# Macaron block: attention between two half-weighted feed-forward stages

A Trainium2 kernel in raw Bass, and a series of changes to it. Each change is traced through the code, then its result is given.

The kernel keeps `x` in SBUF, runs a feed-forward stage, an attention stage over all heads and a second feed-forward stage, and stores the sum to `out_d`. It is written as one instruction list per engine: sync and scalar queues move data, the tensor engine multiplies and transposes into the eight banks of `ps`, and the scalar, vector and Pool engines do activations, normalisation and residual adds. Work goes by batch, by pairs of batches (`unit_batches`) and by attention head (`slot`). Every dependency between engines is a named semaphore with an explicit count, and dependent steps on the vector and Pool engines are chained by `Link`, which increments a semaphore and waits for it.

## The inputs

The reference program's inputs, by name, type and shape:

~~~text
L0_attn_x: float32 [8, 512, 128]
L0_attn_Q: float32 [16, 64, 128]
L0_attn_K: float32 [16, 64, 128]
L0_attn_VO: float32 [16, 128, 128]
L0_ffn_qweights: int32 [6, 128, 128]
L0_ffn_scales: float32 [6, 128, 8]
L0_ffn_biases: float32 [6, 128]
L0_ffn_lora_a: float32 [6, 32, 128]
L0_ffn_lora_b: float32 [6, 128, 32]
L0_ffn_ln_gamma: float32 [3, 128]
L0_ffn_ln_beta: float32 [3, 128]
~~~

## The kernel

This version passes the check below. Parts that the changes do not touch are left out, as marked.

~~~python
import concourse.bass as bass
from concourse import mybir
from contextlib import ExitStack
F32 = mybir.dt.float32
F16 = mybir.dt.float16
BF16 = mybir.dt.bfloat16
I32 = mybir.dt.int32
ALU = mybir.AluOpType
ACT = mybir.ActivationFunctionType
AX = mybir.AxisListType
def macaron(nc, x_d, q_d, k_d, vo_d, qw_d, sc_d, bias_d, la_d, lb_d, gam_d, bet_d, out_d):
    B, T, D = x_d.shape
    H = vo_d.shape[0]
    R = q_d.shape[1] // H
    NL = qw_d.shape[1]
    NB = NL // 2
    G = sc_d.shape[0]
    LR = la_d.shape[0]
    TT = T // 128
    NT = B * TT
    SG = B // 2
    NH = B * H
    RW = D + 1
    UNITS = B // 2
    STEPS = NB * UNITS
    NTOP = 3
    LN_EPS = 1e-5
    MAGIC = float(0x5F3759DF)
    EXPONENT = 0x7F800000
    ONE_BITS2 = float(254 << 23)
    QK_TOP = 2.0 ** -4
    VO_CLAMP = 2.0 ** 14
    ROOT, MIDDLE = 0.6123724579811096, 2.041241407394409
    ctx = ExitStack()
    with ctx:
        def sb(name, shape, dt=F32):
            return ctx.enter_context(nc.sbuf_tensor(name, shape, dt))
        def sem(name):
            return ctx.enter_context(nc.semaphore(name))
# ... lines 40 to 42 left out
        mean_mat = sb("mean_mat", [128, 128])
        qw = sb("qw", [128, NL, D], I32)
        scl = sb("scl", [128, NL, D])
        la = sb("la", [LR, NL, D])
        lb = sb("lb", [LR, NL, D])
        wt = sb("wt", [128, NL, D])
        w_rest = sb("w_rest", [128, NL - 2, D])
        wmean = sb("wmean", [128, NL])
        bias = sb("bias", [128, NL])
        bias_c = sb("bias_c", [128, NB + 1])
        gam = sb("gam", [128, NB])
        bet = sb("bet", [128, NB])
        qk32 = sb("qk32", [128, 2, H * R])
        vo32 = sb("vo32", [128, H, D])
        vo_last = sb("vo_last", [128, H, D])
        w_hi = sb("w_hi", [128, 2, H * R], F16)
        w_lo = sb("w_lo", [128, 2, H * R], F16)
        vo_hi = sb("vo_hi", [128, H, RW + 1], F16)
        vo_lo = sb("vo_lo", [128, H, D], F16)
        vo_amax = sb("vo_amax", [128, 4])
        amax = sb("amax", [128, 4])
        pow2 = sb("pow2", [128, 4])
        inv2 = sb("inv2", [128, 4])
        top = sb("top", [NTOP, 4])
        top_diag = sb("top_diag", [NTOP, 4])
        exp_scale = sb("exp_scale", [128, 1])
        xn_hi = sb("xn_hi", [128, NT, D], F16)
        xn_lo = sb("xn_lo", [128, NT, D], F16)
        xt_hi = sb("xt_hi", [128, B, T], F16)
        xt_lo = sb("xt_lo", [128, B, T], F16)
        stats = sb("stats", [128, NT, 6])
        mv = sb("mv", [128, NT, 2])
# ... lines 75 to 97 left out
        RING = 4
# ... lines 99 to 104 left out
        M_ROW = slice(R, R + 32)
# ... lines 106 to 112 left out
        ps = ctx.enter_context(nc.psum_tensor("ps", [128, 8, 512], F32))
        BANKS = [[5, 4, 0, 1, 2, 3, 6, 7], [0, 1, 2, 3, 5, 4, 6, 7]]
# ... lines 115 to 211 left out
        HPB = H
        SLOTS = range(2, NH)
        PARTS = 6
        def two(k):
            return [k, k + 1]
# ... lines 217 to 223 left out
        def ffn_slots(m):
            k = 16 * (m + 1) + 3
            return {"stats": two(k), "means": [k + 2], "newton": list(range(k + 3, k + 9)), "apply": two(k + 9),
                    "turn": two(k + 11)}
        AHEAD = {"attn": {n: attn_slots(n) for n in range(1, B)}, "ffn": {m: ffn_slots(m) for m in range(B - 1)}}
        MEANS = sorted((AHEAD[kind][b]["means"][0], kind, b) for kind in AHEAD for b in AHEAD[kind])
        def nth_mean(kind, b):
            return [key[1:] for key in MEANS].index((kind, b)) + 1
        def late_at(k, kind, what):
            return [(b, part) for b, slots in AHEAD[kind].items() for part, at_slot in enumerate(slots[what])
                    if at_slot == k]
        def half_tiles(b, h):
            return slice(b * TT + 2 * h, b * TT + 2 * h + 2)
        def half_cols(h):
            return slice(256 * h, 256 * h + 256)
        def half_of(bank_ps, h):
            return bank_ps[:, half_cols(h)].rearrange("p (a t) -> p a t", a=2)
        V_IN = [0, 4, 6]
        A_IN = [1, 2, 3, 5, 7]
        def wait_xhat0(eng, b):
            if b in V_IN:
                eng.wait_ge(xhat_v, V_IN.index(b) + 1)
            else:
                eng.wait_ge(xhat_a, A_IN.index(b) + 1)
        def wait_attn_xhat(eng, n, h):
            if n == 0 and h == 0:
                eng.wait_ge(xhat_v, len(V_IN) + 1)
            else:
                eng.wait_ge(xat_a, 2 * n + h)
        def bf16_top(t):
            return t[:, :].bitcast(BF16).rearrange("p (c h) -> p c h", h=2)[:, :, 1]
        def unit_batches(i):
            return [(c, 2 * (i % UNITS) + c) for c in range(2)]
        def at(f, i, c):
            return (f * STEPS + i) * 2 + c + 1
        def load_scales(eng, g, layers, done):
            rows = 128 // G
            eng.dma_start(scl[rows * g:rows * g + rows, layers, :],
                          sc_d[g][layers, :].partition_broadcast(rows)).then_inc(done, 16)
        class Link:
            def __init__(self, chain=vch):
                self.chain = chain
                self.base, self.n = 0, 0
            def __call__(self, eng, ins):
                self.n += 1
                ins.then_inc(self.chain, 1)
                eng.wait_ge(self.chain, self.base + self.n)
        @block.sync
        def _(sp):
            xv = x_d.rearrange("b (n p) d -> p (b n) d", p=128)
            def load_x(b):
                sp.dma_start(x[:, b * TT:(b + 1) * TT, :], xv[:, b * TT:(b + 1) * TT, :]).then_inc(x_in[b], 16)
            for b in range(SG):
                load_x(b)
            for g in range(G // 2, G):
                load_scales(sp, g, slice(0, 2), w_first_in)
            for b in range(SG, B):
                load_x(b)
            sp.dma_start(qw[:, 2:NL, :], qw_d[:, 2:NL, :]).then_inc(w_rest_in, 16)
            for g in range(G):
                load_scales(sp, g, slice(2, NL), w_rest_in)
            sp.dma_start(gam[:, :], gam_d).then_inc(gb_in, 16)
            sp.dma_start(bet[:, :], bet_d).then_inc(gb_in, 16)
            sp.dma_start(qk32[:, 0, :], q_d).then_inc(a_in, 16)
            sp.dma_start(qk32[:, 1, :], k_d).then_inc(a_in, 16)
            sp.dma_start(vo32[:, :, :], vo_d.rearrange("h d e -> d h e")).then_inc(a_in, 16)
            sp.dma_start(vo_last[:, :, :], vo_d[:, D - 1, :].partition_broadcast(128)).then_inc(a_in, 16)
            def spread(ready, ring, buf):
                def q_halves(e):
                    half = slice(64 * e, 64 * e + 64)
                    sp.dma_start(head_ops[0:64, ring + e, 0, :], pair_ops[half, buf, 0, :]).then_inc(spread_done[buf][e], 16)
                    sp.dma_start(head_ops[64:128, ring + e, 0, :], pair_ops[half, buf, 0, :]).then_inc(spread_done[buf][e], 16)
                def k_halves(e):
                    half = slice(64 * e, 64 * e + 64)
                    sp.dma_start(head_ops[0:64, ring + e, 2:4, :],
                                 pair_ops[half, buf, 2:3, :].to_broadcast([64, 2, T])).then_inc(spread_done[buf][e], 16)
                def lows(e):
                    half = slice(64 * e, 64 * e + 64)
                    sp.dma_start(head_ops[64:128, ring + e, 2, :], pair_ops[half, buf, 3, :]).then_inc(spread_done[buf][e], 16)
                    sp.dma_start(head_ops[0:64, ring + e, 1, :], pair_ops[half, buf, 1, :]).then_inc(spread_done[buf][e], 16)
                sp.wait_ge(qh_ready, ready)
                q_halves(0)
                sp.wait_ge(kh_ready, ready)
                k_halves(0)
                sp.wait_ge(ql_ready, ready)
                sp.wait_ge(kl_ready, ready)
                lows(0)
                q_halves(1)
                k_halves(1)
                lows(1)
            sp.wait_ge(prep_p, 8)
            spread(1, 0, 0)
            spread(2, 2, 1)
            with sp.Fori(0, NH // 4 - 1) as i:
                used = [sp.to_reg(8 * i + 4 * (j + 1)) for j in range(2)]
                ready = [sp.to_reg(2 * i + (j + 3)) for j in range(2)]
                for j in range(2):
                    sp.wait_ge(s_done, used[j])
                    spread(ready[j], 2 * j, j)
            ov = out_d.rearrange("b (n p) d -> p (b n) d", p=128)
            for b in range(B - 1):
                sp.wait_ge(x1_ready, B + b + 1)
                sp.dma_start(ov[:, b * TT:(b + 1) * TT, :], x[:, b * TT:(b + 1) * TT, :]).then_inc(out_sem, 16)
            rows = half_tiles(B - 1, 0)
            sp.wait_ge(x_half, 1)
            sp.dma_start(ov[:, rows, :], x[:, rows, :]).then_inc(out_sem, 16)
            sp.wait_ge(out_sem, 16 * (B + 1))
        @block.gpsimd
        def _(pool):
            pool.memset(ident[:, :], 0.0).then_inc(prep_p, 1)
            pool.memset(mean_mat[:, :], 1.0 / D).then_inc(consts, 1)
            pool.memset(ones_b[:, :], 1.0)
            pool.memset(bias_rows[:, :, :], 0.0).then_inc(bias_clear, 1)
            pool.wait_ge(prep_p, 1)
            pool.affine_select(out=ident[:, :], in_=ident[:, :], compare_op=ALU.not_equal, fill=1.0,
                               base=0, pattern=[[-1, 128]], channel_multiplier=1).then_inc(consts, 1)
            pool.memset(xn_hi[:, :, D - 1:D], 1.0).then_inc(prep_p, 1)
            pool.memset(xn_lo[:, :, D - 1:D], 0.0).then_inc(prep_p, 1)
            pool.memset(mcol[:, :, :, :, :], 0.0).then_inc(prep_p, 1)
            pool.wait_ge(prep_p, 4)
            pool.memset(head_ops[64:128, :, 1, :], 0.0).then_inc(prep_p, 1)
            plink = Link(pch)
            def cubic(y, v, t, u):
                plink(pool, pool.tensor_tensor(t, y, y, ALU.mult))
                plink(pool, pool.tensor_tensor(u, t, v, ALU.mult))
                plink(pool, pool.tensor_scalar(t, u, 0.375, -1.25, ALU.mult, ALU.add))
                plink(pool, pool.tensor_tensor(t, t, u, ALU.mult))
                plink(pool, pool.tensor_scalar(t, t, 1.0, 1.875, ALU.mult, ALU.add))
                return pool.tensor_tensor(y, y, t, ALU.mult)
            def newton(f, i):
                y, v = u_rstd[:, i % UNITS, :], u_var[:, i % UNITS, :]
                if f * STEPS + i:
                    pool.wait_ge(rstd_ready, f * STEPS + i)
                pool.wait_ge(seed_ready, f * STEPS + i + 1)
                plink(pool, pool.tensor_tensor(u_t[:, :], y, y, ALU.mult))
                plink(pool, pool.tensor_tensor(u_u[:, :], u_t[:, :], v, ALU.mult))
                plink(pool, pool.tensor_scalar(u_t[:, :], u_u[:, :], -0.5, 1.5, ALU.mult, ALU.add))
                plink(pool, pool.tensor_tensor(y, y, u_t[:, :], ALU.mult))
                cubic(y, v, u_t[:, :], u_u[:, :]).then_inc(rstd_ready, 1)
            def fold_last(h):
                pool.tensor_tensor(vo32[:, h:h + 2, :], vo32[:, h:h + 2, :], vo_last[:, h:h + 2, :],
                                   ALU.subtract).then_inc(vo_folded, 1)
            def weight_low(n):
                pool.wait_ge(prep_a, 2 + n)
                pool.tensor_tensor(w_lo[:, n, :], qk32[:, n, :], w_hi[:, n, :], ALU.subtract).then_inc(prep_p, 1)
            def vo_low(h):
                heads = slice(h * H // 2, (h + 1) * H // 2)
                pool.wait_ge(prep_a, 4 + h)
                pool.tensor_tensor(vo_lo[:, heads, :], vo32[:, heads, :], vo_hi[:, heads, 0:D],
                                   ALU.subtract).then_inc(prep_p, 1)
            def xn_low(b, h):
                tiles = half_tiles(b, h)
                pool.wait_ge(xnh_ready, 2 * b + h + 1)
                pool.tensor_tensor(xn_lo[:, tiles, 0:D - 1], xhat[:, tiles, 0:D - 1], xn_hi[:, tiles, 0:D - 1],
                                   ALU.subtract).then_inc(xnl_ready, 1)
            def late_newton(kind, b, part):
                tiles = slice(b * TT, (b + 1) * TT)
# ... lines 381 to 399 left out
            def scale_weights(dst, layers):
                plink(pool, pool.tensor_scalar(dst, qw[:, layers, :], 1.0 / 7.5, -1.0, ALU.mult, ALU.add))
                return pool.tensor_tensor(dst, dst, scl[:, layers, :], ALU.mult)
            def clear_heads(part):
                pool.wait_ge(rstd_ready, part + 5)
                if part == 0:
                    pool.memset(head_ops[64:128, :, 3, :], 0.0).then_inc(prep_p, 1)
                else:
                    pool.memset(head_ops[64:65, 2 * part - 2:2 * part, 3, :], 1.0).then_inc(prep_p, 1)
                pool.wait_ge(prep_p, 6 + part)
            def middle_norm():
                summed, plain, tiles = slice(2 * TT, 3 * TT), slice(3 * TT, 4 * TT), slice(2 * TT, 4 * TT)
                v, y, r, u = var[:, tiles], rstd[:, tiles], rs_t[:, tiles], rs_u[:, tiles]
                pool.wait_ge(sums_done, 2)
                plink(pool, pool.tensor_scalar(var[:, summed], mv[:, summed, 1], 1.0 / D, LN_EPS, ALU.mult, ALU.add))
                pool.wait_ge(means_in, 1)
                plink(pool, pool.tensor_scalar(var[:, plain], mv[:, plain, 1], 1.0, LN_EPS, ALU.mult, ALU.add))
                plink(pool, pool.tensor_scalar(y.bitcast(I32), v.bitcast(I32), -0.5, MAGIC, ALU.mult, ALU.add))
                plink(pool, pool.tensor_tensor(r, y, y, ALU.mult))
                plink(pool, pool.tensor_tensor(u, r, v, ALU.mult))
                plink(pool, pool.tensor_scalar(r, u, -0.5, 1.5, ALU.mult, ALU.add))
                plink(pool, pool.tensor_tensor(y, y, r, ALU.mult))
                plink(pool, cubic(y, v, r, u))
                plink(pool, pool.tensor_tensor(u, mv[:, tiles, 0], y, ALU.mult))
                pool.tensor_scalar(shift[:, tiles], u, -1.0, None, ALU.mult).then_inc(middle_ready, 1)
            pool.wait_ge(prep_p, 5)
            pool.wait_ge(w_first_in, 16 * (G + 1))
            scale_weights(wt[:, 0:2, :], slice(0, 2)).then_inc(first_scaled, 1)
            middle_norm()
            pool.wait_ge(w_rest_in, 16 * (G + 1))
            scale_weights(w_rest[:, :, :], slice(2, NL)).then_inc(rest_scaled, 1)
            for i in range(STEPS):
                newton(0, i)
                if i == 1:
                    pool.wait_ge(a_in, 16 * 4)
                if i in (1, 2, 3):
                    for h in range(0 if i == 1 else 4 * i, 4 * i + 4, 2):
                        fold_last(h)
                if i in (4, 5, 6):
                    clear_heads(i - 4)
                if i in (9, 10):
                    weight_low(i - 9)
            pool.wait_ge(xhat_v, len(V_IN) + 1)
            vo_low(0)
            vo_low(1)
            xn_low(0, 0)
            xn_low(0, 1)
            def add_half(c):
# ... lines 448 to 450 left out
                rows = x[:, b * TT:(b + 1) * TT, :]
                pool.tensor_tensor(rows, rows, o_sb[:, c, :, :], ALU.add).then_inc(x1_ready, 1)
            add_half(0)
            add_half(1)
# ... lines 455 to 459 left out
            def add_out(k):
# ... lines 461 to 464 left out
                rows = x[:, b * TT:(b + 1) * TT, :]
                pool.tensor_tensor(rows, rows, o_sb[:, k % 2, :, :], ALU.add).then_inc(x_added, 1)
            def late(k):
                for kind in ("attn", "ffn"):
# ... lines 469 to 487 left out
        def _(act):
# ... lines 489 to 497 left out
            def pre(b):
                act.wait_ge(pre_t, b + 1)
                nc.scalar.activation(hT[:, b, :], bank[0][b], ACT.Copy).then_inc(h0_ready, 1)
            def pre_half(b, h, src):
                act.wait_ge(pre_t, 3 * B if b == B - 1 else B + 2 * b + h + 1)
                dst = hT[:, b, half_cols(h)].rearrange("p (a t) -> p a t", a=2)
                nc.scalar.activation(dst, src, ACT.Copy).then_inc(h0_ready, 1)
            def apply_half(b, h, done):
# ... lines 506 to 508 left out
                ins.then_inc(done, 1)
            def norm_apply(b):
                for t in range(b * TT, (b + 1) * TT):
                    ins = nc.scalar.activation(xhat[:, t, :], x[:, t, :], ACT.Identity, scale=rstd[:, t:t + 1],
                                               bias=shift[:, t:t + 1])
                ins.then_inc(xhat_a, 1)
# ... lines 515 to 542 left out
            def halves_tokens(b, h):
                wait_attn_xhat(act, b, h)
                tiles = half_tiles(b, h)
                nc.scalar.activation(xn_hi[:, tiles, 0:D - 1], xhat[:, tiles, 0:D - 1], ACT.Copy).then_inc(xnh_ready, 1)
            def halves_turned(b, h, src):
                act.wait_ge(xn_t, 2 if b == 0 else 2 * b + h + 1)
                dst = xt_hi[:, b, half_cols(h)].rearrange("p (a t) -> p a t", a=2)
                nc.scalar.activation(dst, src, ACT.Copy).then_inc(xth_ready, 1)
# ... lines 551 to 568 left out
            def lora_rest_copied():
                act.wait_ge(prep_pe, 2)
                nc.scalar.activation(wt[:, 2:NL, :].rearrange("p n d -> p (n d)"), lora_rest,
                                     ACT.Copy).then_inc(lora_copied, 1)
# ... lines 573 to 610 left out
            def q_high(pair, buf):
                act.wait_ge(q_proj, pair + 1)
                nc.scalar.activation(pair_ops[:, buf, 0, :], q_ps[pair], ACT.Copy).then_inc(qh_ready, 1)
            def k_high(pair, buf):
                act.wait_ge(k_proj, pair + 1)
                nc.scalar.activation(pair_ops[:, buf, 2, :], pj_ps, ACT.Copy).then_inc(kh_ready, 1)
            def exps(k, a):
                act.wait_ge(s_done, 2 * k + (a + 1))
                nc.scalar.activation(p32[:, k % 2, 2 * a:2 * a + 2, :], s_ps[a], ACT.Exp,
                                     scale=exp_scale[:, 0:1]).then_inc(exp_done, 1)
            def p_high(k, a):
                act.wait_ge(exp_done, 2 * k + (a + 1))
                nc.scalar.activation(p_hi[:, k % 2, 2 * a:2 * a + 2, :], p32[:, k % 2, 2 * a:2 * a + 2, :],
                                     ACT.Copy).then_inc(phi_done, 1)
            def y_high(k):
                act.wait_ge(av_half, 2 * k + 2)
                nc.scalar.activation(y_hi[:, :], y_ps, ACT.Copy).then_inc(yh_ready, 1)
            def pair_free(pair, buf):
                act.wait_ge(spread_done[buf][0], 80 * (pair // 2))
                act.wait_ge(spread_done[buf][1], 80 * (pair // 2))
                act.wait_ge(max_mm, 4 * (pair - 1))
# ... lines 632 to 715 left out
            for i in range(4, STEPS + 3):
                if i > 4:
                    gelu(1, i - 3)
                if i < STEPS:
                    squares(1, i)
            rows = half_tiles(B - 1, 1)
            act.wait_ge(x_half, 2)
            act.dma_start(out_d.rearrange("b (n p) d -> p (b n) d", p=128)[:, rows, :], x[:, rows, :]).then_inc(out_sem, 16)
        @block.vector
        def _(dve):
            link = Link()
            def rsqrt(tiles):
                v, y, r, u = var[:, tiles], rstd[:, tiles], rs_t[:, tiles], rs_u[:, tiles]
                link(dve, nc.vector.tensor_scalar(v, mv[:, tiles, 1], LN_EPS, None, ALU.add))
                link(dve, nc.vector.tensor_scalar(y.bitcast(I32), v.bitcast(I32), -0.5, MAGIC, ALU.mult, ALU.add))
                link(dve, nc.vector.scalar_tensor_tensor(r, y, -0.5, y, ALU.mult, ALU.mult))
                link(dve, nc.vector.tensor_tensor(u, r, v, ALU.mult))
                link(dve, nc.vector.scalar_tensor_tensor(y, u, 1.5, y, ALU.add, ALU.mult))
                link(dve, nc.vector.scalar_tensor_tensor(r, y, -ROOT, y, ALU.mult, ALU.mult))
                link(dve, nc.vector.tensor_tensor(u, r, v, ALU.mult))
                link(dve, nc.vector.scalar_tensor_tensor(r, u, MIDDLE, u, ALU.add, ALU.mult))
                link(dve, nc.vector.scalar_tensor_tensor(y, r, 1.875, y, ALU.add, ALU.mult))
            def weight_maxima(n):
                if n < 2:
                    dve.wait_ge(a_in, 16 * 4)
                    nc.vector.tensor_reduce(amax[:, n:n + 1], qk32[:, n, :], AX.X, ALU.max, apply_absolute_value=True)
                    return
                q = n - 2
                heads = slice(q * H // 4, (q + 1) * H // 4)
                dve.wait_ge(vo_folded, 2 * (q + 1))
                link(dve, nc.vector.tensor_reduce(vo_amax[:, q:q + 1], vo32[:, heads, :].rearrange("p h d -> p (h d)"),
                                                  AX.X, ALU.max, apply_absolute_value=True))
                if q == 3:
                    link(dve, nc.vector.tensor_reduce(amax[:, 2:3], vo_amax[:, :], AX.X, ALU.max))
                    nc.vector.tensor_scalar(amax[:, 0:3], amax[:, 0:3], 1e-30, None, ALU.max).then_inc(prep_v, 1)
            def weight_tops():
                dve.wait_ge(top_turned, 1)
                link(dve, nc.vector.tensor_reduce(top[:, 0:1], top_rows, AX.X, ALU.max))
                link(dve, nc.vector.tensor_scalar(top[:, 1:2].bitcast(I32), top[:, 0:1].bitcast(I32), EXPONENT, None,
                                                  ALU.bitwise_and))
# ... lines 756 to 769 left out
            def norm_stats(tiles):
                for t in range(tiles.start, tiles.stop):
                    ins = nc.vector.bn_stats(stats[:, t, :], x[:, t, :])
                link(dve, ins)
            def norm_means(tiles):
                for t in range(tiles.start, tiles.stop):
                    ins = nc.vector.bn_aggr(mv[:, t, :], stats[:, t, :])
                link(dve, ins)
            def norm_sigmas(tiles):
                rsqrt(tiles)
                nc.vector.scalar_tensor_tensor(shift[:, tiles], mv[:, tiles, 0], -1.0, rstd[:, tiles], ALU.mult,
                                               ALU.mult).then_inc(moments_ready, 1)
            def norm_apply(tiles):
                for t in range(tiles.start, tiles.stop):
                    ins = nc.vector.tensor_scalar(xhat[:, t, :], x[:, t, :], mv[:, t, 0:1], rstd[:, t:t + 1],
                                                  ALU.subtract, ALU.mult)
                ins.then_inc(xhat_v, 1)
            def batch_tiles(b, count=1):
                return slice(b * TT, (b + count) * TT)
            def late_means(b):
                for t in range(b * TT, (b + 1) * TT):
                    ins = nc.vector.bn_aggr(mv[:, t, :], stats[:, t, :])
                ins.then_inc(nmean_ready, 1)
            def input_stats(batches):
                for b in batches:
                    dve.wait_ge(x_in[b], 16)
                    norm_stats(batch_tiles(b))
            def split_bias():
# ... lines 798 to 803 left out
                nc.vector.tensor_tensor(bias_parts[:, :, 2], bias_mid[:, :], bf16_top(bias_mid),
                                        ALU.subtract).then_inc(bias_split, 1)
            def centre(first, last):
                link(dve, nc.vector.tensor_reduce(wmean[:, first:last:2], wt[:, first:last:2, :], AX.X, ALU.add))
                link(dve, nc.vector.tensor_scalar(wmean[:, first:last:2], wmean[:, first:last:2], -1.0 / D, None,
# ... lines 809 to 827 left out
            def seed(f, i):
                q = i % UNITS
                dve.wait_ge(sq_ready, at(f, i, 1))
                link(dve, nc.vector.tensor_scalar(u_var[:, q, :], sumsq[:, q, :], 1.0 / D, LN_EPS, ALU.mult, ALU.add))
                nc.vector.tensor_scalar(u_rstd[:, q, :].bitcast(I32), u_var[:, q, :].bitcast(I32), -0.5, MAGIC,
                                        ALU.mult, ALU.add).then_inc(seed_ready, 1)
            def z_scaled(f, i):
                dve.wait_ge(rstd_ready, f * STEPS + i + 1)
                for c, b in unit_batches(i):
                    tiles = "p (t d) -> p t d"
                    scale = u_rstd[:, i % UNITS, c * TT:(c + 1) * TT].rearrange("p (t a) -> p t a", a=1)
                    nc.vector.tensor_tensor(work_b[:, b, :].rearrange(tiles, d=D), bank[f][b].rearrange(tiles, d=D),
                                            scale.to_broadcast([128, TT, D]), ALU.mult).then_inc(z_full, 1)
            def step_h(f, i, c):
                n, b = i // UNITS, 2 * (i % UNITS) + c
                dve.wait_ge(lin2_done, at(f, i, c))
                nc.vector.scalar_tensor_tensor(hT[:, b, :], bank[f][b], bias[:, 2 * n + 1:2 * n + 2], hT[:, b, :],
                                               ALU.add, ALU.add).then_inc(h_ready, 1)
            def weight_scaled(n):
                nc.vector.tensor_scalar(qk32[:, n, :], qk32[:, n, :], inv2[:, n:n + 1], None,
                                        ALU.mult).then_inc(w_scaled, 1)
            def vo_weight_scaled(h):
                heads = slice(h * H // 2, (h + 1) * H // 2)
                nc.vector.tensor_scalar(vo32[:, heads, :], vo32[:, heads, :], inv2[:, 2:3], None,
                                        ALU.mult).then_inc(w_scaled, 1)
            def step_x(f, i, c):
                b = 2 * (i % UNITS) + c
                dve.wait_ge(lin2_done, at(f, i, c))
                rows = x[:, b * TT:(b + 1) * TT, :].rearrange("p a d -> p (a d)")
                nc.vector.scalar_tensor_tensor(rows, bank[f][b], 0.5, rows, ALU.mult, ALU.add).then_inc(x1_ready, 1)
            def split(b, h, src):
                dve.wait_ge(xth_ready, 2 if b == 0 else 2 * b + h + 1)
                lo, hi = [t[:, b, half_cols(h)].rearrange("p (a t) -> p a t", a=2) for t in (xt_lo, xt_hi)]
                nc.vector.tensor_tensor(lo, src, hi, ALU.subtract).then_inc(xsplit_done, 1)
# ... lines 862 to 922 left out
            def q_low(pair, buf):
                dve.wait_ge(qh_ready, pair + 1)
                nc.vector.tensor_tensor(pair_ops[:, buf, 1, :], q_ps[pair], pair_ops[:, buf, 0, :],
                                        ALU.subtract).then_inc(ql_ready, 1)
            def k_low(pair, buf):
                dve.wait_ge(kh_ready, pair + 1)
                nc.vector.tensor_tensor(pair_ops[:, buf, 3, :], pj_ps, pair_ops[:, buf, 2, :],
                                        ALU.subtract).then_inc(kl_ready, 1)
            def reduce_max(pair, t):
                dve.wait_ge(max_mm, 4 * pair + t + 1)
                nc.vector.tensor_reduce(mcol[:, pair % 2, :, t, 0], max_ps[pair == 1][t % 2], AX.X, ALU.max,
                                        negate=True).then_inc(max_red, 1)
            def row_max(k):
                pair, ring = k // 2, k % 4
# ... lines 937 to 944 left out
            def y_low(k):
                dve.wait_ge(yh_ready, k + 1)
                nc.vector.tensor_tensor(y_lo[:, :], y_ps, y_hi[:, :], ALU.subtract).then_inc(yl_ready, 1)
            def scale_out(k):
                if k >= 1:
# ... lines 950 to 957 left out
                nc.vector.tensor_tensor(o_sb[:, k % 2, :, :].rearrange("p (a b) d -> p a b d", a=2),
                                        o_ps[:, :, :, 0:D], scale, ALU.mult).then_inc(o_scaled, 1)
            def scale_add(k):
                dve.wait_ge(o_scaled, k)
# ... lines 962 to 982 left out
            def pair_free(pair, buf):
                dve.wait_ge(spread_done[buf][0], 80 * (pair // 2))
                dve.wait_ge(spread_done[buf][1], 80 * (pair // 2))
# ... lines 986 to 1032 left out
            scale_out(0)
            reduce_max(2, 3)
            y_low(1)
            late(1)
            q_low(3, 1)
            for k in SLOTS:
                slot(k)
            z_scaled(1, 0)
            scale_add(NH - 1)
            dve.wait_ge(o_scaled, NH)
            norm_stats(batch_tiles(B - 1))
            norm_means(batch_tiles(B - 1))
            z_scaled(1, 1)
            norm_sigmas(batch_tiles(B - 1))
            dve.wait_ge(moments_ready, 4)
            for h in range(2):
                norm_apply(half_tiles(B - 1, h))
            seed(1, 2)
            def add_bias(i):
                for c, b in unit_batches(i):
                    dve.wait_ge(lin1_done, at(1, i, c))
                    nc.vector.tensor_scalar(hT[:, b, :], hT[:, b, :], bias[:, NL - 1:NL], None,
                                            ALU.add).then_inc(h_biased, 1)
            def step(i):
                for c in range(2):
                    if i < STEPS - UNITS:
                        step_h(1, i, c)
                    else:
                        step_x(1, i, c)
            for i in range(3, STEPS - 1):
                step(i - 3)
                seed(1, i)
                z_scaled(1, i - 1)
# ... lines 1066 to 1075 left out
            for h in range(2):
                rows = half_tiles(B - 1, h)
                dve.wait_ge(end_half, h + 1)
                nc.vector.scalar_tensor_tensor(x[:, rows, :], half_of(bank[1][2 + h], 0), 0.5, x[:, rows, :], ALU.mult,
                                               ALU.add).then_inc(x_half, 1)
        @block.tensor
        def _(pe):
            def keep_warm(count):
                for n in range(count):
                    nc.tensor.matmul(warm_ps, mean_mat[:, :], mean_mat[:, :], start=True, stop=True)
            pe.wait_ge(consts, 1)
            keep_warm(9)
            pe.wait_ge(bias_in, 16)
            nc.tensor.matmul(bmean_ps, mean_mat[:, :], bias[:, :], start=True, stop=True).then_inc(bmean_done, 1)
            keep_warm(2)
            pe.wait_ge(consts, 2)
# ... lines 1092 to 1110 left out
            def turn_half(dst, src, h, done):
                for t in range(2):
                    ins = nc.tensor.transpose(dst[:, t, :], src(2 * h + t), ident[:, :])
                ins.then_inc(done, 1)
            def x_tile(b):
                return lambda t: xhat[:, b * TT + t, :]
            def pre(b):
                wait_xhat0(pe, b)
                turn(bank[0][b], x_tile(b), pre_t)
            def lin1(f, i, halves=(0, 1)):
                n = i // UNITS
                for c, b in [unit_batches(i)[c] for c in halves]:
                    if n == 0:
                        pe.wait_ge(h0_ready, B + 2 * b + 2 if f else b + 1)
                    else:
                        pe.wait_ge(h_ready, (f * (NB - 1) + n - 1) * B + b + 1)
                    row = bias_rows[:, n, :].rearrange("p (a d) -> p a d", a=1).to_broadcast([128, TT, D])
                    nc.tensor.matmul(bank[f][b].rearrange("p (t d) -> p t d", d=D), ones_b[:, :], row,
                                     start=True, stop=False)
                    for t in range(TT):
                        ins = nc.tensor.matmul(bank[f][b][:, t * D:(t + 1) * D], hT[:, b, t * 128:(t + 1) * 128],
                                               wt[:, 2 * n, :], start=False, stop=(t == TT - 1))
                    ins.then_inc(lin1_done, 1)
            def turn_z(f, i, halves=(0, 1)):
                for c, b in [unit_batches(i)[c] for c in halves]:
                    pe.wait_ge(z_full, at(f, i, c))
                    for t in range(TT):
                        cols = slice(t * 128, (t + 1) * 128)
                        ins = nc.tensor.transpose(bank[f][b][:, cols], work_b[:, b, cols], ident[:, :])
                    ins.then_inc(z_turned, 1)
# ... lines 1141 to 1144 left out
            def spread_tops(i):
                pe.wait_ge(top_ready, 1)
                pe.wait_ge(z_full, at(0, i, 0))
                nc.tensor.matmul(top_cols, mean_mat[0:NTOP, :], top_diag[:, 0:NTOP], start=True,
                                 stop=True).then_inc(top_spread, 1)
            def lin2(f, i, halves=(0, 1)):
                n = i // UNITS
                for c, b in [unit_batches(i)[c] for c in halves]:
                    pe.wait_ge(gl_ready, at(f, i, c))
                    if n < NB - 1:
                        nc.tensor.matmul(bank[f][b], wt[:, 2 * n + 1, :], work_a[:, b, :], start=True,
                                         stop=True).then_inc(lin2_done, 1)
                        continue
                    if f == 1:
                        pe.wait_ge(h_biased, b + 1)
                    for t in range(TT):
                        cols = slice(t * 128, (t + 1) * 128)
                        nc.tensor.matmul(bank[f][b][:, cols], hT[:, b, cols], ident[:, :], is_transpose=True,
                                         start=(t == 0), stop=False)
                    if f == 0:
                        row = bias_rows[:, NB, :].rearrange("p (a d) -> p a d", a=1).to_broadcast([128, TT, D])
                        nc.tensor.matmul(bank[f][b].rearrange("p (t d) -> p t d", d=D), ones_b[:, :], row,
                                         start=False, stop=False)
                    for t in range(TT):
                        cols = slice(t * 128, (t + 1) * 128)
                        ins = nc.tensor.matmul(bank[f][b][:, cols], work_a[:, b, cols], wt[:, 2 * n + 1, :],
                                               start=False, stop=(t == TT - 1))
                    ins.then_inc(lin2_done, 1)
# ... lines 1173 to 1222 left out
            def project(dst, which, col, batch, done):
# ... lines 1224 to 1228 left out
                nc.tensor.matmul(dst, hi, xl, start=False, stop=False)
                nc.tensor.matmul(dst, lo, xh, start=False, stop=True).then_inc(done, 1)
            def maxima(pair, t):
                buf = pair % 2
# ... lines 1233 to 1237 left out
            def scores(k, ring, a):
                for u in (2 * a, 2 * a + 1):
                    keys = slice(u * 128, (u + 1) * 128)
                    nc.tensor.matmul(s_ps[a][:, u % 2, :], k1[:, ring, keys], q1[:, ring, :], start=True, stop=False)
                    ins = nc.tensor.matmul(s_ps[a][:, u % 2, :], k2[:, ring, keys], q2[:, ring, :],
                                           start=False, stop=True)
                ins.then_inc(s_done, 1)
            def weigh(k, u):
                row = (k // HPB) * TT + u
                nc.tensor.matmul(y_ps, xn_hi[:, row, :], p_hi[:, k % 2, u, :], start=(u == 0), stop=False)
                nc.tensor.matmul(y_ps, xn_lo[:, row, :], p_hi[:, k % 2, u, :], start=False, stop=False)
                ins = nc.tensor.matmul(y_ps, xn_hi[:, row, :], p_lo[:, k % 2, u, :], start=False, stop=(u == TT - 1))
                if u % 2 == 1:
                    ins.then_inc(av_half, 1)
            def outputs(k):
                vh, vl = vo_hi[:, k % HPB, 0:RW], vo_lo[:, k % HPB, :]
                pe.wait_ge(yh_ready, k + 1)
                if k >= 1:
                    pe.wait_ge(o_scaled, k)
                pe.wait_ge(*late_reader[0])
                def high(t):
                    cols, o = slice(t * 128, (t + 1) * 128), o_ps[:, t // 2, t % 2, :]
                    nc.tensor.matmul(o, y_hi[:, cols], vh, start=True, stop=False)
                    nc.tensor.matmul(o[:, 0:D], y_hi[:, cols], vl, start=False, stop=False)
                def low(t):
                    cols, o = slice(t * 128, (t + 1) * 128), o_ps[:, t // 2, t % 2, :]
                    return nc.tensor.matmul(o, y_lo[:, cols], vh, start=False, stop=True)
                groups = [(0, 2), (1,), (3,)] if k == NH - 1 else [(t,) for t in range(TT)]
                for n, group in enumerate(groups):
                    for t in group:
                        high(t)
                    if n == 0:
                        pe.wait_ge(yl_ready, k + 1)
                    for t in group:
                        ins = low(t)
                ins.then_inc(o_done, 1)
            def project_k(pair):
                batch = 2 * pair // HPB
                if 2 * pair % HPB == 0:
                    pe.wait_ge(xsplit_done, 2 * batch + 2)
                if pair in (1, 2):
                    pe.wait_ge(kl_ready, pair)
                elif pair:
                    pe.wait_ge(ql_ready, pair)
                project(pj_ps, 1, (2 * pair % HPB) * R, batch, k_proj)
            def project_q(pair):
                if pair == 1:
                    pe.wait_ge(ql_ready, 1)
                elif pair:
                    pe.wait_ge(kl_ready, pair + 1)
# ... lines 1288 to 1302 left out
            def head_ready(k):
                ring = k % 4
                pe.wait_ge(m_ready, k + 1)
                pe.wait_ge(spread_done[ring // 2][ring % 2], 80 * (k // 4 + 1))
            def pair_ready(pair):
                pe.wait_ge(qh_ready, pair + 1)
                pe.wait_ge(kh_ready, pair + 1)
            def slot(k):
# ... lines 1311 to 1323 left out
                if k % HPB == 0:
                    pe.wait_ge(xnl_ready, 2 * (k // HPB) + 2)
                pe.wait_ge(plo_done, 2 * k + 1)
                weigh(k, 0)
# ... lines 1328 to 1382 left out
            pe.wait_ge(ql_ready, 2)
            pe.wait_ge(xnl_ready, 2)
            pe.wait_ge(plo_done, 1)
            weigh(0, 0)
# ... lines 1387 to 1416 left out
            maxima(2, 3)
            weigh(1, 3)
            project_q(3)
            for k in SLOTS:
                if k == NH - 1:
                    pe.wait_ge(exp_done, 2 * NH)
                slot(k)
            lin1(1, 2, [0])
            outputs(NH - 1)
            pe.wait_ge(yl_ready, NH)
            turn_z(1, 0, [0])
            lin1(1, 2, [1])
            turn_z(1, 0, [1])
            lin2(1, 0)
            turn_z(1, 1)
            pe.wait_ge(o_scaled, NH)
            pe.wait_ge(*late_reader[0])
            lin1(1, 3, [0])
            lin2(1, 1, [0])
            for h in range(2):
                pe.wait_ge(xhat_v, len(V_IN) + 2 + h)
                turn_half(half_of(bank[1][B - 1], h), x_tile(B - 1), h, pre_t)
            lin2(1, 1, [1])
            lin1(1, 3, [1])
            for i in range(4, STEPS - 1):
                lin1(1, i)
                if i > 4:
                    lin2(1, i - 3)
                turn_z(1, i - 2)
            lin1(1, STEPS - 1)
            turn_z(1, STEPS - 3)
            lin2(1, STEPS - 4)
            turn_z(1, STEPS - 2)
            lin2(1, STEPS - 3)
            lin2(1, STEPS - 2, [0])
            turn_z(1, STEPS - 1)
            lin2(1, STEPS - 2, [1])
# ... lines 1454 to 1464 left out
def kernel(**inputs):
# ... lines 1466 to 1469 left out
    D = a["L0_attn_x"].shape[2]
# ... lines 1471 to 1485 left out
    args = [nc.dram_tensor(n + "_dram", v.shape, mybir.dt.from_np(v.dtype), kind="ExternalInput").ap()
            for n, v in arrays.items()]
    out = nc.dram_tensor("out", a["L0_attn_x"].shape, F32, kind="ExternalOutput").ap()
# ... lines 1489 to 1492 left out
~~~

## The check

Each version is built for the chip and then run in the instruction-level simulator with its race detector on. The run must end, and the outputs must be finite and agree with the reference within bounds. A version can fail by a data race (a PSUM bank conflict among them), a semaphore race, a deadlock, NaN or inf, wrong values, a read of memory that it has not written, or a refusal by the build. The simulator fills memory that was never written with NaN and refuses most reads of bytes that still belong to an earlier tile.

## Change 1, to the kernel above

~~~diff
--- before.py
+++ after.py
@@ -1429,12 +1429,12 @@
             turn_z(1, 0, [1])
             lin2(1, 0)
             turn_z(1, 1)
+            lin2(1, 1, [0])
             pe.wait_ge(o_scaled, NH)
             pe.wait_ge(*late_reader[0])
             lin1(1, 3, [0])
-            lin2(1, 1, [0])
+            pe.wait_ge(xhat_v, len(V_IN) + 2)
             for h in range(2):
-                pe.wait_ge(xhat_v, len(V_IN) + 2 + h)
                 turn_half(half_of(bank[1][B - 1], h), x_tile(B - 1), h, pre_t)
             lin2(1, 1, [1])
             lin1(1, 3, [1])
~~~

The change issues `lin2(1, 1, [0])` before the `o_scaled` and `late_reader` waits, and puts one `xhat_v` wait at `len(V_IN) + 2` before both `turn_half` calls. Two things are to be checked: whether that single count covers every `xhat` tile both `turn_half` calls read, and whether `lin2(1, 1, [0])` in its earlier place depends only on work that completes without later tensor-queue instructions.

The vector block still runs `for h in range(2):` with `norm_apply(half_tiles(B - 1, h))`. `V_IN` and `A_IN` name eight batches, so `B` is 8 and the halves are tiles 28 and 29, then 30 and 31. Each call carries one `ins.then_inc(xhat_v, 1)` on its last tile. The three `V_IN` batches and the first attention half bring `xhat_v` to 4, so these calls raise it to 5 and then 6.

On the tensor queue one wait for `len(V_IN) + 2`, which is 5, precedes both `turn_half` calls. The call for h = 1 transposes `src(2 * h + t)`, tiles 30 and 31. Count 5 says only that tiles 28 and 29 are written, and nothing stands between the two calls. The transpose of tile 30 is therefore unordered against the vector write of tile 30.

The moved `lin2(1, 1, [0])` keeps `pe.wait_ge(gl_ready, at(f, i, c))` and follows `turn_z(1, 1)`, the tensor work just before it in its own step. It takes batch 2's bank, while the overtaken `lin1(1, 3, [0])` takes batch 6's. The fault is the data race on `xhat`.

Verdict: it fails with a data race.

Result: the version failed with a data race.

~~~text
RaceCondition: Single-core race (core 0)
READ(work_a) without proper synchronization with prior op WRITE(work_a) which is DVE instruction #1656, but this READ is only synchronized with DVE instructions through #1655.
Prior Instruction I-8944 : DVE TensorScalarPtr out=[dt.float32@work_a_set+3840:[[4096, 128], [1, 128]]] in=[dt.float32@x_set+3840:[[4096, 128], [1, 128]], dt.float32@mv_set+60:[[64, 128], [1, 1]], dt.float32@rstd_set+30:[[32, 128], [1, 1]]] op0=AluOpType.subtract reverse0=False op1=AluOpType.mult reverse1=False apply_transpose=False is_tensor_scalar_addr=False is_scalar_tensor_tensor=False is_tensor_tensor_scan=False negate_second_output=False 
[cut]
~~~

## Change 2, to the kernel above

~~~diff
--- before.py
+++ after.py
@@ -415,11 +415,11 @@
                 pool.wait_ge(means_in, 1)
                 plink(pool, pool.tensor_scalar(var[:, plain], mv[:, plain, 1], 1.0, LN_EPS, ALU.mult, ALU.add))
                 plink(pool, pool.tensor_scalar(y.bitcast(I32), v.bitcast(I32), -0.5, MAGIC, ALU.mult, ALU.add))
-                plink(pool, pool.tensor_tensor(r, y, y, ALU.mult))
-                plink(pool, pool.tensor_tensor(u, r, v, ALU.mult))
-                plink(pool, pool.tensor_scalar(r, u, -0.5, 1.5, ALU.mult, ALU.add))
-                plink(pool, pool.tensor_tensor(y, y, r, ALU.mult))
-                plink(pool, cubic(y, v, r, u))
+                for step in range(3):
+                    plink(pool, pool.tensor_tensor(r, y, y, ALU.mult))
+                    plink(pool, pool.tensor_tensor(u, r, v, ALU.mult))
+                    plink(pool, pool.tensor_scalar(r, u, -0.5, 1.5, ALU.mult, ALU.add))
+                    plink(pool, pool.tensor_tensor(y, y, r, ALU.mult))
                 plink(pool, pool.tensor_tensor(u, mv[:, tiles, 0], y, ALU.mult))
                 pool.tensor_scalar(shift[:, tiles], u, -1.0, None, ALU.mult).then_inc(middle_ready, 1)
             pool.wait_ge(prep_p, 5)
~~~

The change replaces the Newton step and `cubic` call in the Pool engine's `middle_norm` with three identical Newton steps. Two things are to be checked: whether three steps from the `MAGIC` seed bring `rstd` within the bounds, and whether `plink` orders each reuse of `r`, `u` and `y` up to the product that feeds `shift`.

The line before the loop seeds `y` from the bits of `v` with -0.5 and `MAGIC`, leaving an error of about 3.5 %. One pass forms `r` = y², `u` = y²·v, `r` = 1.5 - 0.5·u, and `y` = y·`r`, which is Newton's step for 1/√v. It turns an error e into about 1.5·e²: 2e-3 after the first pass, 5e-6 after the second, and some 4e-11 in exact arithmetic after the third, below float32 rounding. `LN_EPS` is added when `var` is formed, so `v` is above zero and `rstd` is good to float32.

All four instructions of a pass are inside `plink`, which increments `pch` and waits for the new count before Pool issues anything further. `self.n` grows at build time, so twelve links in place of ten still match their waits. Each rewrite of `r` or `u` follows the awaited instruction that read the old value. The third product into `y` is awaited before `mv[:, tiles, 0]` is multiplied by `y`, and that product is awaited before `shift`. `middle_ready` still rises once, after both results exist.

Verdict: it passes the check.

Result: the version passed the check.

## Change 3, to the kernel above

~~~diff
--- before.py
+++ after.py
@@ -355,11 +355,14 @@
                 if f * STEPS + i:
                     pool.wait_ge(rstd_ready, f * STEPS + i)
                 pool.wait_ge(seed_ready, f * STEPS + i + 1)
-                plink(pool, pool.tensor_tensor(u_t[:, :], y, y, ALU.mult))
-                plink(pool, pool.tensor_tensor(u_u[:, :], u_t[:, :], v, ALU.mult))
-                plink(pool, pool.tensor_scalar(u_t[:, :], u_u[:, :], -0.5, 1.5, ALU.mult, ALU.add))
-                plink(pool, pool.tensor_tensor(y, y, u_t[:, :], ALU.mult))
-                cubic(y, v, u_t[:, :], u_u[:, :]).then_inc(rstd_ready, 1)
+                for step in range(3):
+                    plink(pool, pool.tensor_tensor(u_t[:, :], y, y, ALU.mult))
+                    plink(pool, pool.tensor_tensor(u_u[:, :], u_t[:, :], v, ALU.mult))
+                    plink(pool, pool.tensor_scalar(u_t[:, :], u_u[:, :], -0.5, 1.5, ALU.mult, ALU.add))
+                    last = pool.tensor_tensor(y, y, u_t[:, :], ALU.mult)
+                    if step < 2:
+                        plink(pool, last)
+                last.then_inc(rstd_ready, 1)
             def fold_last(h):
                 pool.tensor_tensor(vo32[:, h:h + 2, :], vo32[:, h:h + 2, :], vo_last[:, h:h + 2, :],
                                    ALU.subtract).then_inc(vo_folded, 1)
~~~

The change replaces the Newton step and `cubic` call in the Pool function `newton` with three Newton steps, the last product incrementing `rstd_ready` instead of passing through `plink`. Two things are to be checked: whether each write of `u_t`, `u_u` and `y` is awaited before its next use, across calls too, and whether `rstd_ready` rises once per call, only when `u_rstd` is final and accurate enough.

Inside a pass the first three instructions go through `plink`, and for `step < 2` the fourth does too, so the next pass reads an awaited `y` and rewrites `u_t` after its reader has ended. The last pass leaves only the product `y`·`u_t` outside the chain. The following call begins with `pool.wait_ge(rstd_ready, f * STEPS + i)`, which counts that product, before it writes `u_t`. `u_u` was last read by an awaited `tensor_scalar`. The call at index 0 has no earlier call to await.

`last` is rebound in each pass, and `last.then_inc(rstd_ready, 1)` stands after the loop, so only the third product carries the increment. Each call adds one, which fits `z_scaled`, waiting for `f * STEPS + i + 1`, and `clear_heads`, waiting for `part + 5` after call `i` = `part + 4`.

At that increment `y` has had three Newton steps. The `MAGIC` seed's error of about 3.5 % falls to 2e-3, to 5e-6, and then below float32 rounding. The scale that `z_scaled` reads is final and accurate.

Verdict: it passes the check.

Result: the version passed the check.
